# A change to a kernel

A Trainium2 kernel in Tile for eight cores. Each change is traced through the code before it is run; then its result is given, and at the end why.

## The inputs

From the reference program:

~~~python
kernel_name = 'mk_vit_tower_cls_d1_tok_img512_r4_693f46'
~~~

The reference program's inputs, by name, type and shape, before any split over the cores:

~~~text
x: bfloat16 [128, 64, 64, 128]
cls_tok: bfloat16 [1, 1, 128]
L0_tok_conv_w: bfloat16 [3, 3, 1, 128]
L0_tok_conv_b: bfloat16 [128]
L0_attn_W_proj: bfloat16 [128, 128, 4]
L0_attn_W_filt: bfloat16 [128, 128, 3]
L0_ffn_Wg: bfloat16 [128, 8]
L0_ffn_W1: bfloat16 [8, 128, 512]
L0_ffn_b1: bfloat16 [8, 512]
L0_ffn_W2: bfloat16 [8, 512, 128]
L0_ffn_b2: bfloat16 [8, 128]
L0_ffn_ln_g: bfloat16 [128]
L0_ffn_ln_b: bfloat16 [128]
L0_ffn_out_g: bfloat16 [128]
L0_ffn_out_b: bfloat16 [128]
~~~

## The kernel

This version passes the check below.

~~~python
import contextlib
import numpy as np
import concourse.bass as bass
from concourse import mybir
from concourse.libnrt import PhysicalAddress, logical_to_physical_core_id, get_dma_mask_from_physical
BF = mybir.dt.bfloat16
F32 = mybir.dt.float32
U32 = mybir.dt.uint32
ALU = mybir.AluOpType
ACTF = mybir.ActivationFunctionType
EPS = 1e-5
NPAIR = 8
BATCHES = [(0, 1), (2, 3), (4, 5), (6,), (7,)]
XPAIRS = 4
NCTX = 3
NFFN = 8
SHIFT = 0.25
def input_shard_spec():
    return {"x": (("core_a", "core_b", "hbm"), None, None, None)}
def _bf16(a):
    import ml_dtypes
    return np.ascontiguousarray(np.asarray(a, np.float64).astype(np.float32).astype(ml_dtypes.bfloat16))
def _constants():
    R = np.zeros((2, 64, 3, 2, 8))
    for i in range(2):
        for dy in range(3):
            for oy in range(8):
                lo, hi = 8 * oy - 1 + dy, 8 * oy + 6 + dy
                R[i, max(lo, 0):min(hi, 63) + 1, dy, i, oy] = 1.0 / 64
    R = R.reshape(128, 48)
    t = np.arange(64)[:, None]
    w = np.pi * (2 * np.arange(64)[None, :] + 1) / 128
    C, S = np.cos(t * w), np.sin(t * w)
    def blk(m):
        z = np.zeros((128, 128))
        z[:64, :64] = m
        z[64:, 64:] = m
        return z
    fwd = np.stack([blk(C - S), blk(C), blk(-S)], 1)
    inv = np.stack([blk((C - S).T), blk(-S.T), blk(-C.T)], 1) / 64
    half = 64
    tt = np.arange(65)[:, None]
    fr = 10000.0 ** (-np.arange(half) / half)
    phi = tt * fr[None, :]
    pe = np.concatenate([np.sin(phi), np.cos(phi)], 1)
    Gr, Gi = C.T @ pe[:64], -S.T @ pe[:64]
    dup = lambda g: np.concatenate([g, g], 0).T
    G = np.stack([dup(Gr), dup(Gi - Gr), dup(Gr + Gi),
                  np.concatenate([pe[1:], pe[1:]], 0).T,
                  np.repeat(pe[:1], 128, 0).T], 1)
    ident = np.eye(128)[:, None, :]
    cb = np.concatenate([R.reshape(128, 1, 48).reshape(128, 48), ident.reshape(128, 128),
                         fwd.reshape(128, 384), inv.reshape(128, 384)], 1)
    return _bf16(cb), np.ascontiguousarray(G.reshape(128, 640).astype(np.float32))
class Sched:
    CROSS, SAME = 0.2, 0.12
    def __init__(self):
        self.t = dict(PE=0.0, ACT=0.0, DVE=0.0, POOL=0.0, SP=0.0)
        self.written, self.read = {}, {}
        self.held = set()
        self.streams = []
        self.n = 0
    @staticmethod
    def names(aps):
        return [a if isinstance(a, str) else a.name for a in aps]
    def lag(self, ev, eng):
        t, e = ev
        if e != eng:
            return t + self.CROSS
        return t + (0.0 if e in ("PE", "SP") else self.SAME)
    def earliest(self, op):
        eng = op.eng
        s = self.t[eng]
        for n in op.ins:
            s = max(s, self.lag(self.written[n], eng) if n in self.written and n not in self.held else 1e9)
        for n in op.outs:
            if n in self.written:
                s = max(s, self.lag(self.written[n], eng))
            if n in self.read:
                s = max(s, self.lag(self.read[n], eng))
        return s
    def commit(self, op):
        s = self.earliest(op)
        e = s + op.dur
        print('PRED', op.eng, '%.3f %.3f' % (s, op.dur), op.outs[0] if op.outs else '-')
        self.t[op.eng] = e
        for n in op.ins:
            if e > self.read.get(n, (0, ""))[0]:
                self.read[n] = (e, op.eng)
        for n in op.outs:
            self.written[n] = (e, op.eng)
        op.fn()
    def add(self, gen, prio):
        self.streams.append([gen, prio if isinstance(prio, list) else [prio], None])
    def step(self, s, value=None):
        try:
            s[2] = s[0].send(value)
        except StopIteration:
            s[2] = None
            self.streams.remove(s)
    def issue(self, s):
        for op in s[2]:
            self.commit(op)
        self.step(s)
    def run(self):
        for s in list(self.streams):
            self.step(s)
        while self.streams:
            moved = True
            while moved:
                moved = False
                for s in list(self.streams):
                    r = s[2]
                    if isinstance(r, Queue) and r.items:
                        self.step(s, r.items.pop(0))
                        moved = True
            best = None
            for s in self.streams:
                r = s[2]
                if isinstance(r, Queue):
                    continue
                if isinstance(r, Alloc):
                    if not r.pool.free:
                        continue
                    est = self.t[r.eng]
                    for n in r.ins:
                        est = max(est, self.lag(self.written[n], r.eng) if n in self.written and n not in self.held else 1e9)
                    f = min(r.pool.free, key=self.free_at)
                    est = max(est, self.free_at(f) + self.CROSS)
                else:
                    est = self.earliest(r[0])
                if est > 1e8:
                    continue
                key = (round(est, 3), s[1][0])
                if best is None or key < best[0]:
                    best = (key, s)
            assert best is not None, [(type(s[2]).__name__, s[1][0]) for s in self.streams]
            s = best[1]
            r = s[2]
            if isinstance(r, Alloc):
                f = min(r.pool.free, key=self.free_at)
                r.pool.free.remove(f)
                self.step(s, f)
                assert isinstance(s[2], list)
            self.issue(s)
    def free_at(self, tile):
        n = tile[:].name
        return max(self.read.get(n, (0, ""))[0], self.written.get(n, (0, ""))[0])
class Queue:
    def __init__(self, items=()):
        self.items = list(items)
    def put(self, v):
        self.items.append(v)
class Pool:
    def __init__(self, tiles):
        self.free = list(tiles)
    def put(self, t):
        self.free.append(t)
class Alloc:
    def __init__(self, pool, eng, *ins):
        self.pool, self.eng, self.ins = pool, eng, Sched.names(ins)
class Op:
    def __init__(self, eng, dur, outs, ins, fn):
        self.eng, self.dur, self.fn = eng, dur, fn
        self.outs, self.ins = Sched.names(outs), Sched.names(ins)
def kernel(tc, ins, outs):
    nc = tc.nc
    out = outs[0]
    x = ins["x"]
    cb_np, G_np = _constants()
    cb_d = nc.inline_tensor(cb_np, name="const_bf")
    G_d = nc.inline_tensor(G_np, name="const_g")
    PE, ACT, DVE, POOL, SP = nc.tensor, nc.scalar, nc.vector, nc.gpsimd, nc.sync
    sched = Sched()
    def size(ap):
        n = 1
        for d in ap.shape[1:]:
            n *= d
        return n
    def mm(o, lhsT, rhs, start=True, stop=True, f32=False):
        return Op("PE", max(25, size(rhs) / 1.9 * (4 if f32 else 1)) / 1000, [o], [lhsT, rhs],
                  lambda: PE.matmul(o, lhsT=lhsT, rhs=rhs, start=start, stop=stop))
    def transpose(o, i, ident):
        return Op("PE", 0.07, [o], [i], lambda: PE.transpose(o, i, ident))
    def copy(o, i):
        return [Op("ACT", (51 + 0.833 * size(o)) / 1000, [o], [i], lambda: ACT.copy(out=o, in_=i))]
    def act(o, i, func, **kw):
        return [Op("ACT", (51 + 0.833 * size(o)) / 1000, [o], [i], lambda: ACT.activation(out=o, in_=i, func=func, **kw))]
    def aps(*a):
        return [v for v in a if v is not None and not isinstance(v, (int, float))]
    def dve(name, o, dur=None, reads=(), **kw):
        n = size(o)
        ptr = any(k.startswith("scalar") and v is not None and not isinstance(v, (int, float)) for k, v in kw.items())
        rd = [v for k, v in kw.items() if k in ("in0", "in1", "in_", "in_max", "in_values", "scalar", "scalar1", "scalar2")]
        return [Op("DVE", (65 + 60 * ptr + 1.04 * n) / 1000 if dur is None else dur, [o], aps(*rd), lambda: getattr(DVE, name)(out=o, **kw))]
    def pool(name, o, dur, **kw):
        rd = [v for k, v in kw.items() if k in ("in0", "in1", "in_", "scalar1", "scalar2")]
        return [Op("POOL", dur, [o], aps(*rd), lambda: getattr(POOL, name)(out=o, **kw))]
    with contextlib.ExitStack() as es:
        cpool = es.enter_context(tc.tile_pool(name="const", bufs=1))
        ppool = es.enter_context(tc.tile_pool(name="psum", bufs=1, space=bass.MemoryType.PSUM))
        counter = [0]
        def T(shape, dtype, name):
            return cpool.tile(shape, dtype, name=name)
        def make(n, shape, dtype, name, where=cpool):
            return Pool([where.tile(shape, dtype, name=f"{name}{i}") for i in range(n)])
        ps_s = make(2, [128, 512], F32, "pss", ppool)
        ps_m = make(2, [128, 512], F32, "psm", ppool)
        ps_h = make(2, [128, 512], F32, "psh", ppool)
        ps_o = make(2, [128, 512], F32, "pso", ppool)
        xt = [T([128, 16, 128], BF, f"x{i}") for i in range(4 * XPAIRS)]
        dma = [1.1]
        def moved(tile, nbytes):
            n = tile[:].name
            dma[0] = max(dma[0], sched.read.get(n, (0, ""))[0] + 1.5) + nbytes / 330e3
            sched.written[n] = (dma[0] + 1.6, "SP")
        def load_quarter(p, q):
            t = xt[4 * (p % XPAIRS) + q]
            SP.dma_start(out=t[:], in_=x[2 * p:2 * p + 2, :, 16 * q:16 * q + 16, :].rearrange("i y x c -> (i y) x c"))
            moved(t, 128 * 4096)
        cb = T([128, 944], BF, "cb")
        rows = T([9, 128], BF, "rows")
        rows2 = T([2, 128], BF, "rows2")
        convb = T([1, 128], BF, "convb")
        ACT.dma_start(out=rows[:], in_=ins["L0_tok_conv_w"].rearrange("a b o c -> (a b o) c"))
        ACT.dma_start(out=cb[:], in_=cb_d[:, :])
        moved(cb, 128 * 1888)
        ACT.dma_start(out=convb[:], in_=ins["L0_tok_conv_b"].rearrange("(o c) -> o c", o=1))
        ACT.dma_start(out=rows2[0:1, :], in_=ins["L0_ffn_ln_g"].rearrange("(o c) -> o c", o=1))
        ACT.dma_start(out=rows2[1:2, :], in_=ins["L0_ffn_ln_b"].rearrange("(o c) -> o c", o=1))
        for q in range(4):
            load_quarter(0, q)
        Rm = cb[:, 0:48]
        ident = cb[:, 48:176]
        fwd = [cb[:, 176 + 128 * k:176 + 128 * (k + 1)] for k in range(3)]
        inv = [cb[:, 560 + 128 * k:560 + 128 * (k + 1)] for k in range(3)]
        ACT.preload_act_table(ACTF.Gelu_apprx_tanh)
        mhalf = T([128, 4], F32, "mhalf")
        POOL.memset(mhalf[:], -0.5)
        S_pool = make(NCTX, [128, 15, 16, 8], BF, "S")
        for st in S_pool.free:
            POOL.memset(st[:, 9:15], 0.0)
        b1r = T([1, 8, 512], BF, "b1r")
        POOL.dma_start(out=b1r[:], in_=ins["L0_ffn_b1"].rearrange("(o e) h -> o e h", o=1))
        Wg = T([128, 8], BF, "Wg")
        POOL.dma_start(out=Wg[:], in_=ins["L0_ffn_Wg"][:, :])
        b2 = T([8, 128], BF, "b2")
        POOL.dma_start(out=b2[:], in_=ins["L0_ffn_b2"][:, :])
        og = T([128, 128], BF, "og")
        POOL.dma_start(out=og[:], in_=ins["L0_ffn_out_g"][:].partition_broadcast(128))
        ob = T([128, 128], BF, "ob")
        POOL.dma_start(out=ob[:], in_=ins["L0_ffn_out_b"][:].partition_broadcast(128))
        iota = T([128, 8], F32, "iota")
        POOL.iota(iota[:], pattern=[[1, 8]], base=0, channel_multiplier=0, allow_small_or_imprecise_dtypes=True)
        sched.t["POOL"] = 7.0
        sched.t["ACT"] = 4.0
        Wf = T([128, 384], BF, "Wf")
        SP.dma_start(out=Wf[:], in_=ins["L0_attn_W_filt"].rearrange("w v s -> w (v s)"))
        moved(Wf, 2 ** 17)
        Wp = T([128, 512], BF, "Wp")
        SP.dma_start(out=Wp[:], in_=ins["L0_attn_W_proj"].rearrange("w v s -> w (v s)"))
        moved(Wp, 2 ** 17)
        clsb = T([128, 128], BF, "clsb")
        SP.dma_start(out=clsb[:], in_=ins["cls_tok"][0, 0, :].partition_broadcast(128))
        moved(clsb, 2 ** 16)
        G = T([128, 5, 128], F32, "G")
        SP.dma_start(out=G[:], in_=G_d[:, :].rearrange("p (f k) -> p f k", f=5))
        moved(G, 128 * 2560)
        W1 = [T([128, 4, 512], BF, f"W1_{g}") for g in range(2)]
        W2 = [T([128, 4, 4, 128], BF, f"W2_{g}") for g in range(2)]
        for g in range(2):
            e0, e1 = 4 * g, 4 * g + 4
            SP.dma_start(out=W1[g][:], in_=ins["L0_ffn_W1"][e0:e1].rearrange("e c h -> c e h"))
            moved(W1[g], 2 ** 19)
        for q in range(4):
            load_quarter(1, q)
        for g in range(2):
            e0, e1 = 4 * g, 4 * g + 4
            SP.dma_start(out=W2[g][:].rearrange("p e k d -> p e (k d)"),
                         in_=ins["L0_ffn_W2"][e0:e1].rearrange("e (p k) d -> p e (k d)", k=4))
            moved(W2[g], 2 ** 19)
        for p in range(2, XPAIRS):
            for q in range(4):
                load_quarter(p, q)
        ones = T([1, 128], BF, "ones")
        DVE.memset(ones[:], 1.0)
        ones_s = T([1, 128], BF, "ones_s")
        DVE.memset(ones_s[:], 1.0 / (128 * SHIFT))
        bgm = T([128, 128], F32, "bgm")
        DVE.memset(bgm[:], 1.0 / 128)
        sched.t["DVE"] = 1.0
        for n, t in ((rows, 3.0), (convb, 7.0), (rows2, 9.0), (mhalf, 2.0), (iota, 7.0), (ones, 1.0), (ones_s, 1.0), (bgm, 1.0), (b1r, 9.0), (Wg, 9.0), (b2, 9.0), (og, 9.0), (ob, 9.0)):
            sched.written[n[:].name] = (t, "SP")
        cols = T([128, 9], F32, "cols")
        cols2 = T([128, 2], F32, "cols2")
        lng, lnb = cols2[:, 0:1], cols2[:, 1:2]
        wk15 = T([128, 5, 3], F32, "wk15")
        diag = [T([128, 9, 128], BF, "diag0"), T([128, 6, 128], BF, "diag1")]
        diag_g = T([128, 128], BF, "diag_g")
        identf = T([128, 128], F32, "identf")
        Ff = T([128, 3, 3, 128], F32, "Ff")
        Ft = T([128, 2, 3, 128], F32, "Ft")
        Wgh = T([128, 2, 8], BF, "Wgh")
        bg = T([128, 1], F32, "bg")
        bgb = T([128, 128], BF, "bgb")
        W1f = [T([128, 512], BF, f"W1f{e}") for e in range(8)]
        Wf32 = T([128, 3, 128], F32, "Wf32")
        Wg32 = T([128, 8], F32, "Wg32")
        Wgf = T([128, 8], F32, "Wgf")
        held = [diag[0][:].name, diag[1][:].name, Ff[:].name, Ft[:].name, Wgh[:].name]
        sched.held.update(held)
        def dg(k):
            return diag[0][:, k, :] if k < 9 else diag[1][:, k - 9, :]
        def setup_conv():
            tp = yield Alloc(ps_m, "PE", rows[:], cb[:])
            yield [mm(tp[:, 0:9], rows[:, :], ident[0:9, 0:9])]
            yield dve("tensor_copy", cols[:], in_=tp[:, 0:9])
            ps_m.put(tp)
            cw = cols[:, 0:9].rearrange("p (a b) -> p a b", b=3)
            yield dve("tensor_tensor", wk15[:, 1, :], in0=cw[:, :, 0], in1=cw[:, :, 1], op=ALU.add)
            yield dve("tensor_tensor", wk15[:, 2, :], in0=cw[:, :, 1], in1=cw[:, :, 2], op=ALU.add)
            yield dve("tensor_tensor", wk15[:, 0, :], in0=wk15[:, 1, :], in1=cw[:, :, 2], op=ALU.add)
            yield dve("tensor_copy", wk15[:, 3, :], in_=cw[:, :, 0])
            yield dve("tensor_copy", wk15[:, 4, :], in_=cw[:, :, 2])
            for k in range(15):
                yield dve("tensor_scalar", dg(k), dur=0.16, in0=ident, scalar1=wk15[:, k // 3, k % 3:k % 3 + 1], scalar2=None, op0=ALU.mult)
            sched.held -= set(held[0:2])
            tp = yield Alloc(ps_m, "PE", rows2[:], cb[:])
            yield [mm(tp[:, 0:2], rows2[:, :], ident[0:2, 0:2])]
            yield dve("tensor_copy", cols2[:], in_=tp[:, 0:2])
            ps_m.put(tp)
            yield dve("tensor_scalar", diag_g[:], dur=0.16, in0=ident, scalar1=lng, scalar2=None, op0=ALU.mult)
            yield dve("scalar_tensor_tensor", bg[:], in0=lnb, scalar=1.0 / SHIFT, in1=lng, op0=ALU.mult, op1=ALU.subtract)
            yield dve("tensor_scalar", bgm[:], in0=bgm[:], scalar1=bg[:], scalar2=None, op0=ALU.mult)
            yield dve("tensor_copy", bgb[:], in_=bgm[:])
            yield dve("tensor_copy", identf[:], in_=ident)
        def setup_filters():
            yield dve("tensor_copy", Wf32[:], in_=Wf[:].rearrange("w (v s) -> w s v", s=3))
            for f in (4, 3, 0, 1, 2):
                fp = yield Alloc(ps_m, "PE", G[:], Wf32[:])
                yield [mm(fp[:, 0:384], G[:, f, :], Wf32[:].rearrange("p s v -> p (s v)"), f32=True)]
                src = fp[:, 0:384].rearrange("p (s v) -> p s v", s=3)
                yield copy(Ff[:, :, f, :] if f < 3 else Ft[:, f - 3, :, :], src)
                ps_m.put(fp)
                if f == 3:
                    sched.held.discard(held[3])
            sched.held.discard(held[2])
        def fold_w1():
            for e in range(8):
                up = yield Alloc(ps_m, "PE", W1[e // 4][:], b1r[:], bgb[:])
                group = [mm(up[:], bgb[:], W1[e // 4][:, e % 4, :], True, False),
                         mm(up[:], ones_s[:], b1r[:, e, :], False, e % 2 == 0)]
                if e % 2:
                    group.append(mm(up[:], diag_g[:], W1[e // 4][:, e % 4, :], False, True))
                yield group
                dst = W1f[e][:].rearrange("c (k p) -> c k p", k=4)
                src = up[:].rearrange("c (p k) -> c k p", k=4)
                if e % 2:
                    yield copy(dst, src)
                else:
                    yield dve("scalar_tensor_tensor", dst, in0=W1[e // 4][:, e % 4, :].rearrange("c (p k) -> c k p", k=4),
                              scalar=lng, in1=src, op0=ALU.mult, op1=ALU.add)
                ps_m.put(up)
                if e == 0:
                    yield dve("tensor_copy", Wg32[:], in_=Wg[:])
                    gp = yield Alloc(ps_m, "PE", bgm[:], Wg32[:])
                    yield [mm(gp[:, 0:8], bgm[:], Wg32[:], f32=True)]
                    yield dve("scalar_tensor_tensor", Wgf[:], in0=Wg32[:], scalar=lng, in1=gp[:, 0:8], op0=ALU.mult, op1=ALU.add)
                    ps_m.put(gp)
                    yield dve("tensor_copy", Wgh[:, 0, :], in_=Wgf[:])
                    sched.held.discard(held[4])
                    yield dve("tensor_tensor", Wgh[:, 1, :], in0=Wgf[:], in1=Wgh[:, 0, :], op=ALU.subtract)
                    sched.held.discard(held[4])
        fin = [T([128, 128], BF, f"fin{p}") for p in range(NPAIR)]
        recv = T([128, NPAIR, 8, 128], BF, "recv")
        Ccls = [T([128, 128], BF, f"Ccls{i}") for i in range(3)]
        class Ctx:
            pass
        def front_ctx(i):
            c = Ctx()
            for n, sh, dt in (("h", [128, 128], F32), ("st", [128, 6], F32), ("mv", [128, 2], F32), ("ve", [128, 1], F32),
                              ("r", [128, 1], F32), ("x1", [128, 128], BF), ("x1T", [128, 128], BF), ("xs", [128, 4, 128], BF),
                              ("kf", [128, 3, 128], BF), ("yt", [128, 128], BF), ("yl", [128, 128], F32)):
                setattr(c, n, T(sh, dt, f"{n}_f{i}"))
            return c
        def ffn_ctx(i):
            c = Ctx()
            for n, sh, dt in (("h2", [128, 128], F32), ("st", [128, 6], F32), ("mv", [128, 2], F32), ("ve", [128, 2], F32),
                              ("r", [128, 2], F32), ("xh", [128, 128], BF), ("xl", [128, 128], F32), ("xnT", [128, 128], BF),
                              ("top", [128, 8], F32), ("idx", [128, 8], U32), ("d", [128, 2], F32), ("th", [128, 2], F32),
                              ("eq", [128, 2, 8], F32), ("g12", [128, 2], F32), ("ga", [128, 2, 8], F32), ("gt", [128, 8], F32),
                              ("gT", [8, 128], BF), ("acc", [128, 128], F32)):
                setattr(c, n, T(sh, dt, f"{n}_b{i}"))
            c.begun = Queue()
            return c
        def stats(c, src):
            yield dve("bn_stats", c.st[:], dur=0.2, in_=src)
            yield dve("bn_aggr", c.mv[:], in_=c.st[:])
        def rsqrt(c):
            yield dve("tensor_scalar", c.ve[:, 0:1], in0=c.mv[:, 1:2], scalar1=EPS, scalar2=None, op0=ALU.add)
            yield pool("tensor_tensor", c.r[:, 0:1], 0.5, in0=c.ve[:, 0:1], in1=mhalf[:, 0:1], op=ALU.pow)
        def project(c):
            yield from stats(c, c.h[:])
            yield from rsqrt(c)
            yield dve("tensor_scalar", c.x1[:], in0=c.h[:], scalar1=c.mv[:, 0:1], scalar2=c.r[:], op0=ALU.subtract, op1=ALU.mult)
            tp = yield Alloc(ps_m, "PE", c.x1[:])
            tb = tp[:].bitcast(BF)[:, 0:128]
            yield [transpose(tb, c.x1[:], ident)]
            yield copy(c.x1T[:], tb)
            ps_m.put(tp)
            pp = yield Alloc(ps_m, "PE", c.x1T[:])
            yield [mm(pp[:], c.x1T[:], Wp[:])]
            yield copy(c.xs[:], pp[:].rearrange("p (v s) -> p s v", s=4))
            ps_m.put(pp)
        def ffn_front(c):
            yield from stats(c, c.h2[:])
            yield dve("tensor_scalar", c.ve[:, 0:1], in0=c.mv[:, 1:2], scalar1=EPS, scalar2=None, op0=ALU.add)
            yield dve("tensor_scalar", c.ve[:, 1:2], in0=c.mv[:, 1:2], scalar1=1.0 + EPS, scalar2=EPS * EPS, op0=ALU.mult, op1=ALU.add)
            yield pool("tensor_tensor", c.r[:], 0.66, in0=c.ve[:], in1=mhalf[:, 0:2], op=ALU.pow)
            yield dve("tensor_scalar", c.xh[:], in0=c.h2[:], scalar1=c.mv[:, 0:1], scalar2=c.r[:, 1:2], op0=ALU.subtract, op1=ALU.mult)
            tp = yield Alloc(ps_m, "PE", c.xh[:])
            tb = tp[:].bitcast(BF)[:, 0:128]
            yield [transpose(tb, c.xh[:], ident)]
            yield act(c.xnT[:], tb, ACTF.Copy, bias=SHIFT)
            ps_m.put(tp)
            yield pool("tensor_scalar", c.xl[:], 0.76, in0=c.h2[:], scalar1=c.mv[:, 0:1], scalar2=c.r[:, 0:1], op0=ALU.subtract, op1=ALU.mult)
        def gates_of(c):
            lp = yield Alloc(ps_m, "PE", c.xnT[:], Wgh[:])
            yield [mm(lp[:, 0:8], c.xnT[:], Wgh[:, 0, :], True, False), mm(lp[:, 0:8], c.xnT[:], Wgh[:, 1, :], False, True)]
            yield dve("max", c.top[:], in_=lp[:, 0:8])
            yield dve("max_index", c.idx[:], in_max=c.top[:], in_values=lp[:, 0:8])
            ps_m.put(lp)
            yield dve("tensor_tensor", c.d[:, 0:1], in0=c.top[:, 0:1], in1=c.top[:, 1:2], op=ALU.subtract)
            yield dve("tensor_tensor", c.d[:, 1:2], in0=c.top[:, 1:2], in1=c.top[:, 0:1], op=ALU.subtract)
            yield act(c.th[:], c.d[:], ACTF.Tanh, scale=0.5)
            sh = [128, 2, 8]
            yield dve("tensor_tensor", c.eq[:], in0=c.idx[:, 0:2].unsqueeze(2).broadcast_to(sh), in1=iota[:].unsqueeze(1).broadcast_to(sh), op=ALU.is_equal)
            yield dve("tensor_scalar", c.g12[:], in0=c.th[:], scalar1=0.5, scalar2=0.5, op0=ALU.mult, op1=ALU.add)
            yield dve("tensor_tensor", c.ga[:], in0=c.eq[:], in1=c.g12[:].unsqueeze(2).broadcast_to(sh), op=ALU.mult)
            yield dve("tensor_tensor", c.gt[:], in0=c.ga[:, 0, :], in1=c.ga[:, 1, :], op=ALU.add)
            tp = yield Alloc(ps_m, "PE", c.gt[:], identf[:])
            yield [transpose(tp[0:8, 0:128], c.gt[:], identf[:])]
            yield copy(c.gT[:], tp[0:8, 0:128])
            ps_m.put(tp)
            bp = yield Alloc(ps_m, "PE", c.gT[:])
            yield [mm(bp[:, 0:128], c.gT[:], b2[:])]
            yield dve("tensor_tensor", c.acc[:], in0=bp[:, 0:128], in1=c.xl[:], op=ALU.add)
            ps_m.put(bp)
        def finish(c, dst):
            yield pool("tensor_tensor", c.h2[:], 0.38, in0=c.h2[:], in1=ob[:], op=ALU.add)
            yield from stats(c, c.acc[:])
            yield from rsqrt(c)
            yield dve("scalar_tensor_tensor", c.acc[:], in0=c.acc[:], scalar=c.mv[:, 0:1], in1=og[:], op0=ALU.subtract, op1=ALU.mult)
            yield dve("scalar_tensor_tensor", dst, in0=c.acc[:], scalar=c.r[:, 0:1], in1=c.h2[:], op0=ALU.mult, op1=ALU.add)
        q_sp, q_S, q_ffn, q_done, q_load = Queue(), Queue(), Queue(), Queue(), Queue()
        q_exp, q_hps, q_hT, q_o, q_fin = Queue(), Queue(), Queue(), Queue(), Queue()
        f_free, b_free = Queue([front_ctx(i) for i in range(NCTX)]), Queue([ffn_ctx(i) for i in range(NFFN)])
        hT_pool = make(4, [128, 4, 128], BF, "hT")
        def pooling():
            for p in range(NPAIR):
                for q in range(4):
                    t = xt[4 * (p % XPAIRS) + q]
                    sp = yield Alloc(ps_s, "PE", t[:], cb[:])
                    sv = sp[:, 0:288].rearrange("p (o s k) -> p o s k", o=2, s=9)
                    group = []
                    for o in range(2):
                        for xi in range(8):
                            seg = 1 if xi == 0 else (2 if xi == 7 else 0)
                            group.append(mm(sv[:, o, 3 * seg:3 * seg + 3, :].rearrange("p a b -> p (a b)"), t[:, 8 * o + xi, :], Rm,
                                            xi in (0, 1, 7), xi in (0, 6, 7)))
                    yield group
                    q_sp.put(sp)
                    if p + XPAIRS < NPAIR:
                        load_quarter(p + XPAIRS, q)
        def evacuate():
            for p in range(NPAIR):
                S = None
                for q in range(4):
                    sp = yield q_sp
                    sv = sp[:, 0:288].rearrange("p (o s k) -> p s o k", o=2, s=9)
                    if q == 0:
                        S = yield Alloc(S_pool, "ACT", sp[:])
                    yield copy(S[:, 0:9, :, 2 * q:2 * q + 2].rearrange("p s k o -> p s o k"), sv)
                    ps_s.put(sp)
                q_S.put((p, S))
        def front(prio):
            while True:
                c = yield f_free
                item = yield q_S
                if item is None:
                    q_S.put(None)
                    return
                p, S = item
                prio[0] = 1 + p / 10
                yield pool("tensor_copy", S[:, 9:12, :, 1:8], 0.4, in_=S[:, 6:9, :, 0:7])
                yield pool("tensor_copy", S[:, 12:15, :, 0:7], 0.4, in_=S[:, 3:6, :, 1:8])
                hp = yield Alloc(ps_m, "PE", S[:], diag[0][:], diag[1][:], convb[:])
                yield [mm(hp[:, 0:128], ones[:], convb[:], True, False)] + [
                    mm(hp[:, 0:128], S[:, k, :, :].rearrange("p a b -> p (a b)"), dg(k), False, k == 14) for k in range(15)]
                S_pool.put(S)
                yield copy(c.h[:], hp[:, 0:128])
                ps_m.put(hp)
                yield from project(c)
                y = c.xs[:, 0, :]
                b = yield b_free
                for i in range(3):
                    yf = yield Alloc(ps_m, "PE", y)
                    yield [mm(yf[:, 128 * f:128 * (f + 1)], fwd[f], y) for f in range(3)]
                    yield dve("tensor_tensor", c.kf[:], in0=yf[:, 0:384].rearrange("p (f v) -> p f v", f=3), in1=Ff[:, i, :, :], op=ALU.mult)
                    ps_m.put(yf)
                    zp = yield Alloc(ps_m, "PE", c.kf[:], Ccls[i][:])
                    yield [mm(zp[:, 0:128], ident, Ccls[i][:], True, False)] + [
                        mm(zp[:, 0:128], inv[f], c.kf[:, f, :], False, f == 2) for f in range(3)]
                    if i < 2:
                        yield dve("tensor_tensor", c.yt[:], in0=zp[:, 0:128], in1=c.xs[:, i + 1, :], op=ALU.mult)
                        y = c.yt[:]
                    else:
                        yield dve("tensor_tensor", c.yl[:], in0=zp[:, 0:128], in1=c.xs[:, 3, :], op=ALU.mult)
                    ps_m.put(zp)
                yield dve("tensor_tensor", b.h2[:], in0=c.yl[:], in1=c.h[:], op=ALU.add)
                f_free.put(c)
                yield from ffn_front(b)
                q_exp.put((p, b))
                yield from gates_of(b)
                b.begun.put(p)
                if p == NPAIR - 1:
                    q_S.put(None)
        def expert_up():
            for _ in range(NPAIR):
                p, b = yield q_exp
                for e in range(8):
                    hps = yield Alloc(ps_h, "PE", b.xnT[:], W1f[e][:])
                    yield [mm(hps[:, 128 * k:128 * (k + 1)], W1f[e][:, 128 * k:128 * (k + 1)], b.xnT[:]) for k in range(4)]
                    q_hps.put((p, b, e, hps))
        def expert_act():
            for _ in range(8 * NPAIR):
                p, b, e, hps = yield q_hps
                hT = yield Alloc(hT_pool, "ACT", hps[:])
                yield act(hT[:].rearrange("p k t -> p (k t)"), hps[:], ACTF.Gelu_apprx_tanh)
                ps_h.put(hps)
                q_hT.put((p, b, e, hT))
        def expert_down():
            for _ in range(8 * NPAIR):
                p, b, e, hT = yield q_hT
                o = yield Alloc(ps_o, "PE", hT[:], W2[e // 4][:])
                yield [mm(o[:, 0:128], hT[:, k, :], W2[e // 4][:, e % 4, k, :], k == 0, k == 3) for k in range(4)]
                hT_pool.put(hT)
                q_o.put((p, b, e, o))
        def expert_sum():
            for _ in range(8 * NPAIR):
                p, b, e, o = yield q_o
                if e == 0:
                    yield b.begun
                yield dve("scalar_tensor_tensor", b.acc[:], in0=o[:, 0:128], scalar=b.gt[:, e:e + 1], in1=b.acc[:], op0=ALU.mult, op1=ALU.add)
                ps_o.put(o)
                if e == 7:
                    q_fin.put((p, b))
        def finishing():
            for _ in range(NPAIR):
                p, b = yield q_fin
                yield from finish(b, fin[p][:])
                b_free.put(b)
                q_done.put(p)
        fin_cls = T([128, 128], BF, "fin_cls")
        cf, cbk = front_ctx("c"), ffn_ctx("c")
        zc = T([128, 128], F32, "zc")
        ycn = T([128, 128], F32, "ycn")
        hTc = T([128, 8, 4], F32, "hTc")
        hgc = T([128, 8, 4], BF, "hgc")
        ocol = T([128, 1], F32, "ocol")
        q_cls = Queue()
        def cls_front():
            yield dve("tensor_copy", cf.h[:], in_=clsb[:])
            yield from project(cf)
            yc = cf.xs[:, 0, :]
            for i in range(3):
                yield dve("tensor_tensor", Ccls[i][:], in0=Ft[:, 0, i, :], in1=yc, op=ALU.mult)
                yield dve("tensor_tensor", zc[:], in0=Ft[:, 1, i, :], in1=yc, op=ALU.mult)
                yield dve("tensor_tensor", ycn[:], in0=zc[:], in1=cf.xs[:, i + 1, :], op=ALU.mult)
                yc = ycn[:]
            yield dve("tensor_tensor", cbk.h2[:], in0=cf.h[:], in1=yc, op=ALU.add)
            q_cls.put(1)
        def cls_ffn():
            yield q_cls
            c = cbk
            yield from ffn_front(c)
            yield from gates_of(c)
            hps = yield Alloc(ps_h, "PE", *[w[:] for w in W1f])
            yield [mm(hps[:, 4 * e + k:4 * e + k + 1], W1f[e][:, 128 * k:128 * (k + 1)], c.xnT[:, 0:1]) for e in range(8) for k in range(4)]
            yield act(hTc[:].rearrange("p e k -> p (e k)"), hps[:, 0:32], ACTF.Gelu_apprx_tanh)
            ps_h.put(hps)
            yield dve("tensor_tensor", hgc[:], in0=hTc[:], in1=c.gt[:].unsqueeze(2).broadcast_to([128, 8, 4]), op=ALU.mult)
            op = yield Alloc(ps_o, "PE", hgc[:], W2[0][:], W2[1][:])
            hgf = hgc[:].rearrange("p e k -> p (e k)")
            yield [mm(op[:, 0:1], W2[ek // 16][:, ek // 4 % 4, ek % 4, :], hgf[:, ek:ek + 1], ek == 0, ek == 31) for ek in range(32)]
            yield copy(ocol[:], op[:, 0:1])
            ps_o.put(op)
            op = yield Alloc(ps_o, "PE", ocol[:])
            yield [mm(op[:, 0:128], ocol[:].broadcast_to([128, 128]), identf[:], f32=True)]
            yield dve("tensor_tensor", c.acc[:], in0=op[:, 0:128], in1=c.acc[:], op=ALU.add)
            ps_o.put(op)
            yield from finish(c, fin_cls[:])
            q_cls.put(2)
        nb = len(BATCHES)
        v_in = out[:, 1:65, :].rearrange("(r m) t c -> m t r c", r=8)
        POOLE, SPE = mybir.EngineType.Pool, mybir.EngineType.SP
        order = tc.manual_schedule(engines={mybir.EngineType.PE, mybir.EngineType.Activation, mybir.EngineType.DVE, POOLE})
        with order, tc.collective(replica_groups=[list(range(8))], shared_outs=[recv[:]], sems=nb) as cc:
            def exchange(b, stores):
                pairs = BATCHES[b]
                for arm in tc.SwitchCoreId([POOLE, SPE], n=128):
                    r = arm.logical % 8
                    root = logical_to_physical_core_id(arm.logical - r, arm.node_id_4)
                    pa = PhysicalAddress.from_phys(root, node_id=arm.node_id_4)
                    if r:
                        mask = get_dma_mask_from_physical(arm.pa.phys, root)
                        for p in pairs:
                            cc.remote_dma(recv[:, p, r, :], fin[p][:], remote_sem=cc.sems[b],
                                          pid=pa.pnc, routing_id=pa.rid, dma_engine_mask=mask)
                        continue
                    if b == 0:
                        cc.wait_entry_barrier(synchronizes=[recv[:]])
                    if b == 2:
                        SP.dma_start(out=out[:, 0, :], in_=fin_cls[:])
                    for p in pairs:
                        SP.dma_start(out=out[2 * p:2 * p + 2, 1:65, :], in_=fin[p][:])
                    for sb in stores:
                        total = 0
                        for s in range(1, 8):
                            src = logical_to_physical_core_id(arm.logical + s, arm.node_id_4)
                            total += bin(get_dma_mask_from_physical(src, root)).count("1") * len(BATCHES[sb])
                        cc.wait_inc(cc.sems[sb], total, acquire=[recv[:]])
                        for p in BATCHES[sb]:
                            for i in range(2):
                                SP.dma_start(out=v_in[2 * p + i, :, 1:8, :], in_=recv[64 * i:64 * (i + 1), p, 1:8, :])
            def sending():
                for b, pairs in enumerate(BATCHES):
                    for _ in pairs:
                        yield q_done
                    if b == 2:
                        yield q_cls
                    stores = ([b - 1] if b else []) + ([b] if b == nb - 1 else [])
                    yield [Op("POOL", 1.0, [], [fin[p][:] for p in pairs], lambda: exchange(b, stores))]
            sched.add(setup_conv(), 0)
            sched.add(setup_filters(), 4)
            sched.add(cls_front(), 3)
            sched.add(fold_w1(), 5)
            for i in range(NCTX):
                prio = [1]
                sched.add(front(prio), prio)
            sched.add(pooling(), 2)
            sched.add(evacuate(), 0)
            sched.add(expert_act(), 5)
            sched.add(expert_sum(), 6)
            sched.add(expert_down(), 7)
            sched.add(expert_up(), 8)
            sched.add(finishing(), 5)
            sched.add(sending(), 0)
            sched.add(cls_ffn(), 4)
            sched.run()
            print("PREDICTED", sched.t)
~~~

## The check

Each version is built for the chip and then run in the instruction-level simulator with its race detector on. The run must end, and the outputs must be finite and agree with the reference within bounds. A version can fail by a data race, a semaphore race, a deadlock, NaN or inf, wrong values, a read of memory that it has not written, or a refusal by the build. The simulator fills memory that was never written with NaN and refuses most reads of bytes that still belong to an earlier tile. Tile gives a tile its slot at its first write; tiles of one tag take their slots in the order in which the code first writes them, while other ready work may be reordered; a deadlock over slots is found when the kernel is built. The race detector takes semaphore waits and drains, with what follows from them, as order. Queue order serves between TensorE's matmuls and transposes, except in the row-tile case below; on another engine it does not order a compute instruction's write after an earlier compute instruction's read, whatever the distance. It also counts as data races, when nothing orders them, two engines on one PSUM bank and 32-partition quadrant, reads included; two matmuls from different row tiles of one tiling mode into one bank and quadrant; and two Pool instructions in which different Q7 cores both read or both write the same 16 partitions, the cores being counted from each operand's start partition. A wait on an engine's compute instruction covers its earlier compute instructions. Most reads of SBUF or PSUM bytes last written under another tensor's name are refused, padding included.

## Change 1, to the kernel above

~~~diff
--- before.py
+++ after.py
@@ -11,6 +11,7 @@
 EPS = 1e-5
 NPAIR = 8
 BATCHES = [(0, 1), (2, 3), (4, 5), (6,), (7,)]
+LOOK = 0.15
 XPAIRS = 4
 NCTX = 3
 NFFN = 8
@@ -20,6 +21,9 @@
 def _bf16(a):
     import ml_dtypes
     return np.ascontiguousarray(np.asarray(a, np.float64).astype(np.float32).astype(ml_dtypes.bfloat16))
+def _split(a):
+    hi = _bf16(a)
+    return np.ascontiguousarray(np.concatenate([hi, _bf16(a - np.asarray(hi, np.float64))], 1))
 def _constants():
     R = np.zeros((2, 64, 3, 2, 8))
     for i in range(2):
@@ -51,7 +55,7 @@
     ident = np.eye(128)[:, None, :]
     cb = np.concatenate([R.reshape(128, 1, 48).reshape(128, 48), ident.reshape(128, 128),
                          fwd.reshape(128, 384), inv.reshape(128, 384)], 1)
-    return _bf16(cb), np.ascontiguousarray(G.reshape(128, 640).astype(np.float32))
+    return _bf16(cb), _split(G.reshape(128, 640))
 class Sched:
     CROSS, SAME = 0.2, 0.12
     def __init__(self):
@@ -115,6 +119,7 @@
                         self.step(s, r.items.pop(0))
                         moved = True
             best = None
+            cands = []
             for s in self.streams:
                 r = s[2]
                 if isinstance(r, Queue):
@@ -132,17 +137,28 @@
                 if est > 1e8:
                     continue
                 key = (round(est, 3), s[1][0])
+                cands.append((key, s))
                 if best is None or key < best[0]:
                     best = (key, s)
             assert best is not None, [(type(s[2]).__name__, s[1][0]) for s in self.streams]
             s = best[1]
+            eng, lim = self.head(s[2])
+            for key, o in cands:
+                if key[1] < s[1][0] and key[0] < lim and self.head(o[2])[0] == eng and key[0] < best[0][0] + LOOK:
+                    if best[1] is s or key < best[0]:
+                        best = (key, o)
+            s = best[1]
             r = s[2]
             if isinstance(r, Alloc):
                 f = min(r.pool.free, key=self.free_at)
-                r.pool.free.remove(f)
+                r.pool.get(f)
                 self.step(s, f)
                 assert isinstance(s[2], list)
             self.issue(s)
+    def head(self, r):
+        if isinstance(r, Alloc):
+            return r.eng, self.t[r.eng] + 1.0
+        return r[0].eng, self.earliest(r[0]) + sum(o.dur for o in r)
     def free_at(self, tile):
         n = tile[:].name
         return max(self.read.get(n, (0, ""))[0], self.written.get(n, (0, ""))[0])
@@ -152,10 +168,17 @@
     def put(self, v):
         self.items.append(v)
 class Pool:
-    def __init__(self, tiles):
-        self.free = list(tiles)
+    def __init__(self, tiles, cap=1000):
+        self.tiles, self.cap = tiles, cap
+    @property
+    def free(self):
+        return self.tiles if self.cap else []
+    def get(self, t):
+        self.tiles.remove(t)
+        self.cap -= 1
     def put(self, t):
-        self.free.append(t)
+        self.tiles.append(t)
+        self.cap += 1
 class Alloc:
     def __init__(self, pool, eng, *ins):
         self.pool, self.eng, self.ins = pool, eng, Sched.names(ins)
@@ -194,7 +217,7 @@
         rd = [v for k, v in kw.items() if k in ("in0", "in1", "in_", "in_max", "in_values", "scalar", "scalar1", "scalar2")]
         return [Op("DVE", (65 + 60 * ptr + 1.04 * n) / 1000 if dur is None else dur, [o], aps(*rd), lambda: getattr(DVE, name)(out=o, **kw))]
     def pool(name, o, dur, **kw):
-        rd = [v for k, v in kw.items() if k in ("in0", "in1", "in_", "scalar1", "scalar2")]
+        rd = [v for k, v in kw.items() if k in ("in0", "in1", "in_", "scalar", "scalar1", "scalar2")]
         return [Op("POOL", dur, [o], aps(*rd), lambda: getattr(POOL, name)(out=o, **kw))]
     with contextlib.ExitStack() as es:
         cpool = es.enter_context(tc.tile_pool(name="const", bufs=1))
@@ -204,10 +227,8 @@
             return cpool.tile(shape, dtype, name=name)
         def make(n, shape, dtype, name, where=cpool):
             return Pool([where.tile(shape, dtype, name=f"{name}{i}") for i in range(n)])
-        ps_s = make(2, [128, 512], F32, "pss", ppool)
-        ps_m = make(2, [128, 512], F32, "psm", ppool)
-        ps_h = make(2, [128, 512], F32, "psh", ppool)
-        ps_o = make(2, [128, 512], F32, "pso", ppool)
+        banks = [ppool.tile([128, 512], F32, name=f"ps{i}") for i in range(8)]
+        ps_s, ps_m, ps_h, ps_o = Pool(banks, 2), Pool(banks, 4), Pool(banks, 3), Pool(banks, 2)
         xt = [T([128, 16, 128], BF, f"x{i}") for i in range(4 * XPAIRS)]
         dma = [1.1]
         def moved(tile, nbytes):
@@ -263,8 +284,8 @@
         clsb = T([128, 128], BF, "clsb")
         SP.dma_start(out=clsb[:], in_=ins["cls_tok"][0, 0, :].partition_broadcast(128))
         moved(clsb, 2 ** 16)
-        G = T([128, 5, 128], F32, "G")
-        SP.dma_start(out=G[:], in_=G_d[:, :].rearrange("p (f k) -> p f k", f=5))
+        G = T([128, 2, 5, 128], BF, "G")
+        SP.dma_start(out=G[:], in_=G_d[:, :].rearrange("p (a f k) -> p a f k", a=2, f=5))
         moved(G, 128 * 2560)
         W1 = [T([128, 4, 512], BF, f"W1_{g}") for g in range(2)]
         W2 = [T([128, 4, 4, 128], BF, f"W2_{g}") for g in range(2)]
@@ -304,7 +325,6 @@
         bg = T([128, 1], F32, "bg")
         bgb = T([128, 128], BF, "bgb")
         W1f = [T([128, 512], BF, f"W1f{e}") for e in range(8)]
-        Wf32 = T([128, 3, 128], F32, "Wf32")
         Wg32 = T([128, 8], F32, "Wg32")
         Wgf = T([128, 8], F32, "Wgf")
         held = [diag[0][:].name, diag[1][:].name, Ff[:].name, Ft[:].name, Wgh[:].name]
@@ -335,11 +355,10 @@
             yield dve("tensor_copy", bgb[:], in_=bgm[:])
             yield dve("tensor_copy", identf[:], in_=ident)
         def setup_filters():
-            yield dve("tensor_copy", Wf32[:], in_=Wf[:].rearrange("w (v s) -> w s v", s=3))
             for f in (4, 3, 0, 1, 2):
-                fp = yield Alloc(ps_m, "PE", G[:], Wf32[:])
-                yield [mm(fp[:, 0:384], G[:, f, :], Wf32[:].rearrange("p s v -> p (s v)"), f32=True)]
-                src = fp[:, 0:384].rearrange("p (s v) -> p s v", s=3)
+                fp = yield Alloc(ps_m, "PE", G[:], Wf[:])
+                yield [mm(fp[:, 0:384], G[:, a, f, :], Wf[:], a == 0, a == 1) for a in range(2)]
+                src = fp[:, 0:384].rearrange("p (v s) -> p s v", s=3)
                 yield copy(Ff[:, :, f, :] if f < 3 else Ft[:, f - 3, :, :], src)
                 ps_m.put(fp)
                 if f == 3:
@@ -397,7 +416,7 @@
             yield dve("bn_stats", c.st[:], dur=0.2, in_=src)
             yield dve("bn_aggr", c.mv[:], in_=c.st[:])
         def rsqrt(c):
-            yield dve("tensor_scalar", c.ve[:, 0:1], in0=c.mv[:, 1:2], scalar1=EPS, scalar2=None, op0=ALU.add)
+            yield pool("tensor_scalar", c.ve[:, 0:1], 0.1, in0=c.mv[:, 1:2], scalar1=EPS, scalar2=None, op0=ALU.add)
             yield pool("tensor_tensor", c.r[:, 0:1], 0.5, in0=c.ve[:, 0:1], in1=mhalf[:, 0:1], op=ALU.pow)
         def project(c):
             yield from stats(c, c.h[:])
@@ -414,8 +433,8 @@
             ps_m.put(pp)
         def ffn_front(c):
             yield from stats(c, c.h2[:])
-            yield dve("tensor_scalar", c.ve[:, 0:1], in0=c.mv[:, 1:2], scalar1=EPS, scalar2=None, op0=ALU.add)
-            yield dve("tensor_scalar", c.ve[:, 1:2], in0=c.mv[:, 1:2], scalar1=1.0 + EPS, scalar2=EPS * EPS, op0=ALU.mult, op1=ALU.add)
+            yield pool("tensor_scalar", c.ve[:, 0:1], 0.1, in0=c.mv[:, 1:2], scalar1=EPS, scalar2=None, op0=ALU.add)
+            yield pool("tensor_scalar", c.ve[:, 1:2], 0.1, in0=c.mv[:, 1:2], scalar1=1.0 + EPS, scalar2=EPS * EPS, op0=ALU.mult, op1=ALU.add)
             yield pool("tensor_tensor", c.r[:], 0.66, in0=c.ve[:], in1=mhalf[:, 0:2], op=ALU.pow)
             yield dve("tensor_scalar", c.xh[:], in0=c.h2[:], scalar1=c.mv[:, 0:1], scalar2=c.r[:, 1:2], op0=ALU.subtract, op1=ALU.mult)
             tp = yield Alloc(ps_m, "PE", c.xh[:])
@@ -430,14 +449,14 @@
             yield dve("max", c.top[:], in_=lp[:, 0:8])
             yield dve("max_index", c.idx[:], in_max=c.top[:], in_values=lp[:, 0:8])
             ps_m.put(lp)
-            yield dve("tensor_tensor", c.d[:, 0:1], in0=c.top[:, 0:1], in1=c.top[:, 1:2], op=ALU.subtract)
-            yield dve("tensor_tensor", c.d[:, 1:2], in0=c.top[:, 1:2], in1=c.top[:, 0:1], op=ALU.subtract)
+            yield pool("tensor_tensor", c.d[:, 0:1], 0.1, in0=c.top[:, 0:1], in1=c.top[:, 1:2], op=ALU.subtract)
+            yield pool("tensor_tensor", c.d[:, 1:2], 0.1, in0=c.top[:, 1:2], in1=c.top[:, 0:1], op=ALU.subtract)
             yield act(c.th[:], c.d[:], ACTF.Tanh, scale=0.5)
             sh = [128, 2, 8]
-            yield dve("tensor_tensor", c.eq[:], in0=c.idx[:, 0:2].unsqueeze(2).broadcast_to(sh), in1=iota[:].unsqueeze(1).broadcast_to(sh), op=ALU.is_equal)
-            yield dve("tensor_scalar", c.g12[:], in0=c.th[:], scalar1=0.5, scalar2=0.5, op0=ALU.mult, op1=ALU.add)
-            yield dve("tensor_tensor", c.ga[:], in0=c.eq[:], in1=c.g12[:].unsqueeze(2).broadcast_to(sh), op=ALU.mult)
-            yield dve("tensor_tensor", c.gt[:], in0=c.ga[:, 0, :], in1=c.ga[:, 1, :], op=ALU.add)
+            yield pool("tensor_tensor", c.eq[:], 0.14, in0=c.idx[:, 0:2].unsqueeze(2).broadcast_to(sh), in1=iota[:].unsqueeze(1).broadcast_to(sh), op=ALU.is_equal)
+            yield pool("tensor_scalar", c.g12[:], 0.1, in0=c.th[:], scalar1=0.5, scalar2=0.5, op0=ALU.mult, op1=ALU.add)
+            yield pool("tensor_tensor", c.ga[:], 0.14, in0=c.eq[:], in1=c.g12[:].unsqueeze(2).broadcast_to(sh), op=ALU.mult)
+            yield pool("tensor_tensor", c.gt[:], 0.12, in0=c.ga[:, 0, :], in1=c.ga[:, 1, :], op=ALU.add)
             tp = yield Alloc(ps_m, "PE", c.gt[:], identf[:])
             yield [transpose(tp[0:8, 0:128], c.gt[:], identf[:])]
             yield copy(c.gT[:], tp[0:8, 0:128])
@@ -446,12 +465,13 @@
             yield [mm(bp[:, 0:128], c.gT[:], b2[:])]
             yield dve("tensor_tensor", c.acc[:], in0=bp[:, 0:128], in1=c.xl[:], op=ALU.add)
             ps_m.put(bp)
-        def finish(c, dst):
+        def finish(c, dst, late):
             yield pool("tensor_tensor", c.h2[:], 0.38, in0=c.h2[:], in1=ob[:], op=ALU.add)
             yield from stats(c, c.acc[:])
             yield from rsqrt(c)
-            yield dve("scalar_tensor_tensor", c.acc[:], in0=c.acc[:], scalar=c.mv[:, 0:1], in1=og[:], op0=ALU.subtract, op1=ALU.mult)
-            yield dve("scalar_tensor_tensor", dst, in0=c.acc[:], scalar=c.r[:, 0:1], in1=c.h2[:], op0=ALU.mult, op1=ALU.add)
+            eng = dve if late else (lambda name, o, **kw: pool(name, o, 0.76, **kw))
+            yield eng("scalar_tensor_tensor", c.acc[:], in0=c.acc[:], scalar=c.mv[:, 0:1], in1=og[:], op0=ALU.subtract, op1=ALU.mult)
+            yield eng("scalar_tensor_tensor", dst, in0=c.acc[:], scalar=c.r[:, 0:1], in1=c.h2[:], op0=ALU.mult, op1=ALU.add)
         q_sp, q_S, q_ffn, q_done, q_load = Queue(), Queue(), Queue(), Queue(), Queue()
         q_exp, q_hps, q_hT, q_o, q_fin = Queue(), Queue(), Queue(), Queue(), Queue()
         f_free, b_free = Queue([front_ctx(i) for i in range(NCTX)]), Queue([ffn_ctx(i) for i in range(NFFN)])
@@ -558,7 +578,7 @@
         def finishing():
             for _ in range(NPAIR):
                 p, b = yield q_fin
-                yield from finish(b, fin[p][:])
+                yield from finish(b, fin[p][:], p >= NPAIR - 2)
                 b_free.put(b)
                 q_done.put(p)
         fin_cls = T([128, 128], BF, "fin_cls")
@@ -599,7 +619,7 @@
             yield [mm(op[:, 0:128], ocol[:].broadcast_to([128, 128]), identf[:], f32=True)]
             yield dve("tensor_tensor", c.acc[:], in0=op[:, 0:128], in1=c.acc[:], op=ALU.add)
             ps_o.put(op)
-            yield from finish(c, fin_cls[:])
+            yield from finish(c, fin_cls[:], False)
             q_cls.put(2)
         nb = len(BATCHES)
         v_in = out[:, 1:65, :].rearrange("(r m) t c -> m t r c", r=8)
~~~

### Trace

1. The hunks in order:
   - `LOOK = 0.15`: a constant of the Python list scheduler.
   - `_split` and `_constants`: `const_g` becomes bf16 [128, 1280], a high part then a low part.
   - `run` and `head`: a lower-priority-number candidate on the same engine may be chosen ahead of the earliest one.
   - `Pool`: gains `cap`, `get` and a `free` property over a possibly shared list.
   - `pool(...)`: also lists `scalar` among its reads.
   - PSUM: eight tiles `ps0`..`ps7`, shared by four pools with caps 2, 4, 3, 2.
   - `G` becomes [128, 2, 5, 128] bf16; `Wf32` goes; filter products become two bf16 matmuls, read as `(v s)`.
   - `rsqrt`, `ffn_front`, `gates_of`: small DVE instructions move to Pool.
   - `finish`: its two `scalar_tensor_tensor` move to Pool unless `late`; callers pass `p >= NPAIR - 2` or `False`.

2. `const_g` layout. `np.concatenate([hi, lo], 1)` gives columns 0..639 high and 640..1279 low. `"p (a f k) -> p a f k", a=2, f=5` gives k = 128, with a as the high/low index. Per partition that is 2·640·2 = 2560 bytes, equal to the earlier 640·4. One DMA with no cast fills all of `G`.

3. Filter product. `mm(fp[:, 0:384], G[:, a, f, :], Wf[:], a == 0, a == 1)`: contraction is 128 and the output is 384 fp32 columns, within one bank. a = 0 starts and a = 1 accumulates on the same bytes. Both operands are bf16. The removed `Wf32` reordered to (s v); now `Wf` stays (v s), and `src` is `"p (v s) -> p s v"`, so Ff[:, s, f, v] receives the same element. The high/low split keeps about 16 bits of the constant, and `Wf` was bf16 already. Values close. No reader of `Wf32` remains.

4. Do the eight PSUM tiles fit? Each is 512·4 = 2048 bytes, one bank, and there are eight banks. All four `Pool` objects hold the same list, so `tiles.remove(t)` in one hides the bank from the others until `put`. A bank therefore has one user at a time in emission order, and its name never changes between users, so Tile sees each reuse as a dependency on one tile.

5. Bank contents on reuse. The conv chain starts with `ones`/`convb` at start True, `zp` with `ident` at start True, and the expert down product with `k == 0`. The Trainium skill says a starting matmul clears the written-bits of the whole bank in its quadrants; no two groups are interleaved in one bank, because a list is issued whole by `issue`. In pooling, xi = 0 opens and ends segment 1, xi = 1..6 run segment 0, and xi = 7 opens and ends segment 2, so no open sum is cleared. A bf16 transpose is read only at its own 128 columns.

6. Do matmuls of different row tiles meet in one bank? Short contractions are K = 1 (`ones`, `ones_s`), K = 9, K = 2 and K = 8; every operand starts at partition 0. No second row tile exists.

7. Can the caps starve? They total 11 over 8 banks. With s = 2, h = 3, o = 2 held, one bank is left for m, so `gates_of` can advance and release `b.begun`, which `expert_sum` needs to free o. If s 2 + m 4 + h 2 fill the eight, an m holder waits only for compute instructions, except `yf`, which waits for `Ff` while `held`. At that time three fronts can hold m, leaving the cap one more for `setup_filters`; of the h users only `cls_ffn` can exist, so s 2 + m 3 + h 1 = 6 and a bank is free. `fold_w1` may take the last m slot briefly, but it returns it after its evacuation. No cycle, and `assert best is not None` holds.

8. The look-ahead. A candidate enters `cands` only with `est <= 1e8`, so an override never emits a read before its write by name. The exception is a name covering two writes: `Wgh`. `sched.held.discard(held[4])` runs after `Wgh[:, 0, :]` is issued and before `Wgh[:, 1, :]`. Could `gates_of` be emitted between them? It would need `xnT` ready at that moment, with a DVE override pushing the second write past the matmul's 0.2 lag.

9. Rough times by the scheduler's own costs: `W1_0` is written near 13.4, the e = 0 fold and `Wgh` near 16 to 17. The class row is loaded near 10.8, projection ends near 14, its three layers near 17, and `ffn_front` near 20. Pair 0 has its last quarter near 9.8, `h` near 13.6, projection near 17.4, three layers near 23, `ffn_front` near 26. The gap is about three microseconds, while one override costs a few tenths. `fold_w1` has priority 5, so several overrides can hit it; the hazard looks unlikely, not excluded.

10. Pool legality of the moved instructions. `mv`, `ve`, `top`, `d`, `idx`, `th`, `g12`, `eq`, `ga`, `gt`, `acc`, `og`, `h2` are all SBUF, so the Trainium skill's ban on PSUM for GpSimd is kept. `max`, `max_index` and the `acc` sums that read PSUM stay on DVE. The is_equal mixes U32 `idx` with fp32 `iota`; values 0..7 are exact in fp32. `scalar_tensor_tensor` on Pool is a new form; the Trainium skill does not say whether Pool takes it. `tensor_scalar` with two per-partition pointers is already issued there for `xl`.

11. Pool ordering. The GpSimd page warns that consecutive Pool instructions are no barrier between cores. Every new operand starts at partition 0 and spans 128, so core k reads and writes only its own 16 partitions in each. `ve` is written in two columns, then read by the pow; `acc` is rewritten in place, then read; Tile generates waits for these dependencies.

12. `fin[p]` for p = 0..5 and `fin_cls` now come from Pool and are read by DMAs in `exchange`. The remote DMA reads `fin[p][:]`, a tracked tile, and the Op lists the same names, so it is emitted after the writes; Tile's dependency supplies the completion wait. Does Pool waiting in `exchange` close a cycle? Core 0 waits for other cores' batch b − 1, and those send without waiting on core 0 beyond the entry barrier of batch 0. No cycle.

13. Out-of-order pairs: `q_done` counts only. If pair 2 finished before pair 1, the batch 0 Op would still have `fin[1]` unwritten, `earliest` above 1e8, and be skipped. At b = 2 `q_cls` yields 2, because the earlier 1 was taken by `cls_ffn`, which waits from the first step. `fin_cls` is then written.

14. Weighing: no certain fault was found. The riskiest new access is a bank passed between pools, closed by `self.tiles.remove(t)` on the shared list together with the unchanged tile name. Remaining doubts are whether the build takes `scalar_tensor_tensor` on Pool, and the narrow `Wgh` window. The forecast is a pass.

Verdict before the run: it passes the check (chance of passing: 75 in 100).

### Result

The version was refused by the build.

~~~text
AssertionError: tensor_tensor on nc.gpsimd: is_equal with in0 dt.uint32, in1 dt.float32 and out dt.float32 has no Pool-engine datapath: with a floating-point out the Pool engine runs only pow, or add, subtract and mult on floating-point inputs (neuron-cc: NCC_IBIR766 "the Pool engine only supports pow/add/subtract/mult for float TensorTensor", or NCC_IXCG966 / NCC_IXCG083 when in0 is a 32- or 64-bit integer); use nc.vector.tensor_tensor
~~~

## Trying a fix

The message refuses a `tensor_tensor` on `nc.gpsimd`: `is_equal` with in0 uint32, in1 float32 and out float32. Only the `c.eq[:]` line of `gates_of` has that form: `c.idx` is U32, `iota` and `c.eq` are F32. The change moved it from `dve` to `pool`. Step 10 weighed the exactness of the values 0..7, not the operation. With a floating-point out, Pool's `tensor_tensor` runs only pow, or add, subtract and mult on floating-point inputs, so casting `idx` would not admit the comparison. The repair issues it on an engine that takes it, and the message names `nc.vector`. The other moved `tensor_tensor` calls, for `d`, `ga` and `gt`, are subtract, mult and add on F32, and those for `r` are pow; they stay on Pool.

~~~diff
--- before.py
+++ after.py
@@ -454,5 +454,5 @@
             yield act(c.th[:], c.d[:], ACTF.Tanh, scale=0.5)
             sh = [128, 2, 8]
-            yield pool("tensor_tensor", c.eq[:], 0.14, in0=c.idx[:, 0:2].unsqueeze(2).broadcast_to(sh), in1=iota[:].unsqueeze(1).broadcast_to(sh), op=ALU.is_equal)
+            yield dve("tensor_tensor", c.eq[:], in0=c.idx[:, 0:2].unsqueeze(2).broadcast_to(sh), in1=iota[:].unsqueeze(1).broadcast_to(sh), op=ALU.is_equal)
             yield pool("tensor_scalar", c.g12[:], 0.1, in0=c.th[:], scalar1=0.5, scalar2=0.5, op0=ALU.mult, op1=ALU.add)
             yield pool("tensor_tensor", c.ga[:], 0.14, in0=c.eq[:], in1=c.g12[:].unsqueeze(2).broadcast_to(sh), op=ALU.mult)
~~~

The comparison returns to the form the passing kernel used, and Pool then reads `c.eq` through a dependency that Tile tracks. The refusal may have hidden a second one: `finish` issues `scalar_tensor_tensor` on Pool only after the gates, so the build may not yet have reached that form. The narrow window between the two `Wgh` writes also remains, and the engine order shifts slightly. The Pool form is the larger risk, but a pass is still somewhat likelier. Chance of passing: 60 in 100.

The patched version was refused by the build.

~~~text
ValueError: I-1179: Engine Pool is invalid for TensorScalarPtr instruction. Must be DVE. A scalar_tensor_tensor runs only on the Vector engine (DVE), and the compiler refuses the program. Use nc.vector.scalar_tensor_tensor
~~~

### A second try, on top of the first

The first cause was right: the `is_equal` refusal is gone, and another fault that it hid now shows. The message says that a `scalar_tensor_tensor` runs only on DVE, while Pool was given. `gates_of` is issued before `finish`, so the build met `c.eq` first. In `finish` the lambda chosen when `late` is false sends both `scalar_tensor_tensor` instructions to `POOL`; that covers pairs 0 to 5 and the class row. Step 10 left this form open. This repair issues both on DVE for every caller, as the passing kernel did. All other `scalar_tensor_tensor` calls already use `dve`. Splitting these into Pool steps would add instructions and a new bf16 output form. With one engine left, `late` has no use and goes with its two arguments.

~~~diff
--- before.py
+++ after.py
@@ -466,11 +466,10 @@
             yield dve("tensor_tensor", c.acc[:], in0=bp[:, 0:128], in1=c.xl[:], op=ALU.add)
             ps_m.put(bp)
-        def finish(c, dst, late):
+        def finish(c, dst):
             yield pool("tensor_tensor", c.h2[:], 0.38, in0=c.h2[:], in1=ob[:], op=ALU.add)
             yield from stats(c, c.acc[:])
             yield from rsqrt(c)
-            eng = dve if late else (lambda name, o, **kw: pool(name, o, 0.76, **kw))
-            yield eng("scalar_tensor_tensor", c.acc[:], in0=c.acc[:], scalar=c.mv[:, 0:1], in1=og[:], op0=ALU.subtract, op1=ALU.mult)
-            yield eng("scalar_tensor_tensor", dst, in0=c.acc[:], scalar=c.r[:, 0:1], in1=c.h2[:], op0=ALU.mult, op1=ALU.add)
+            yield dve("scalar_tensor_tensor", c.acc[:], in0=c.acc[:], scalar=c.mv[:, 0:1], in1=og[:], op0=ALU.subtract, op1=ALU.mult)
+            yield dve("scalar_tensor_tensor", dst, in0=c.acc[:], scalar=c.r[:, 0:1], in1=c.h2[:], op0=ALU.mult, op1=ALU.add)
         q_sp, q_S, q_ffn, q_done, q_load = Queue(), Queue(), Queue(), Queue(), Queue()
         q_exp, q_hps, q_hT, q_o, q_fin = Queue(), Queue(), Queue(), Queue(), Queue()
@@ -579,5 +578,5 @@
             for _ in range(NPAIR):
                 p, b = yield q_fin
-                yield from finish(b, fin[p][:], p >= NPAIR - 2)
+                yield from finish(b, fin[p][:])
                 b_free.put(b)
                 q_done.put(p)
@@ -620,5 +619,5 @@
             yield dve("tensor_tensor", c.acc[:], in0=op[:, 0:128], in1=c.acc[:], op=ALU.add)
             ps_o.put(op)
-            yield from finish(c, fin_cls[:], False)
+            yield from finish(c, fin_cls[:])
             q_cls.put(2)
         nb = len(BATCHES)
~~~

Both instructions return to the engine and form of the passing kernel, and no `scalar_tensor_tensor` remains on Pool. The Pool instructions kept are `tensor_scalar` with subtract, mult or add, float `tensor_tensor` with admitted operations, and copies. What remains is the change's own risk: eight banks shared by four pools, the new emission order, and the window between the two `Wgh` writes. These have been traced but not yet run, so a pass is likely rather than sure. Chance of passing: 82 in 100.

The patched version passed the check.

The run confirms that both refusals are gone and the remaining changes pass together; no hunk was tested alone, and the patched version was not run on a chip. The patch cures both faults. It gives up the move to Pool of the comparison and of the `finish` pair for pairs 0 to 5 and the class row; Pool forms such as the one for `c.xl` could mend `finish` too. "The Pool instructions kept are" omits `POOL.memset` and `POOL.iota`.

## Why change 1 failed

Two rules from the build decide the case. With a floating-point output, Pool's `tensor_tensor` runs only pow, or add, subtract and mult on floating-point inputs. A `scalar_tensor_tensor` runs only on DVE, whatever its operands. Before change 1, `gates_of` and `finish` issued these instructions through `dve`, which kept them inside both rules.

On a chip. The build refuses this version, so no program exists and nothing reaches a chip.

The trace in hindsight. Step 10 went wrong. It visited the line and wrote "The is_equal mixes U32 `idx` with fp32 `iota`; values 0..7 are exact in fp32". That settles the values, but not whether Pool has the operation for those dtypes. The printed code showed the warning: before the change, Pool's `tensor_tensor` used only `ALU.pow` and `ALU.add` on floating-point tiles, while `is_equal` with a U32 input was always on DVE. Step 14 then left the comparison out of its doubts.

The doubt that steps 10 and 14 did raise, `scalar_tensor_tensor` on Pool, was well founded: the run after the first try refused it. Before the change every such call was on DVE, and `tensor_scalar` on Pool with two pointers was no evidence for it.

The `Wgh` window of steps 8 and 9 still stands in the patched version, which the check accepted. Step 8 ties that window to an override, though an ordinary DVE instruction chosen first could push the second write back as well. Step 9's load times are about 0.4 early, because `moved` starts the first transfer at 0 + 1.5 and not at `dma = [1.1]`; the gap that it reasons from does not change. Step 12 speaks of Pool waiting, but `cc.wait_inc` holds no engine by default: the later reads of `recv` wait, and in the last call they wait for that call's own batch too. Its finding of no cycle stands. Step 7's two bank counts are separate cases, a full set of banks and the time while `Ff` is held, and both add up. The patched version leaves the pools alone, and it passed.

To carry over. When a `tensor_tensor` moves from DVE to Pool, check its operation and all three dtypes against what Pool runs: with a floating-point output, only pow, or add, subtract and mult on floating-point inputs. A `scalar_tensor_tensor` cannot move at all; it runs only on DVE.
